# A change to a kernel

A Trainium2 kernel in raw Bass. Each change is traced through the code before it is run; then its result is given, and at the end why.

## The inputs

From the reference program:

~~~python
kernel_name = 'mk_flamingo_gated_d2_seqx_r4_308b7f'
~~~

The reference program's inputs, by name, type and shape:

~~~text
x: float32 [4, 512, 512]
ctx_1024: float32 [4, 512, 256]
fside_BxSx2_0: float32 [4, 512, 2]
g_xattn: float32 [2]
g_ffn: float32 [2]
L0_xattn_in_proj_w: float32 [512, 256]
L0_xattn_conv_w: float32 [512, 1, 4]
L0_xattn_conv_b: float32 [512]
L0_xattn_x_proj_w: float32 [48, 512]
L0_xattn_dt_proj_w: float32 [512, 16]
L0_xattn_dt_proj_b: float32 [512]
L0_xattn_A_log: float32 [512, 16]
L0_xattn_D: float32 [512]
L0_ffn_gate_w: float32 [512, 16]
L0_ffn_expert_bias: float32 [16]
L0_ffn_shared_gate_w: float32 [512, 256]
L0_ffn_shared_up_w: float32 [512, 256]
L0_ffn_shared_down_w: float32 [256, 512]
L0_ffn_experts_gate_up: float32 [16, 512, 512]
L0_ffn_experts_down: float32 [16, 256, 512]
L1_xattn_Wq: float32 [512, 512]
L1_xattn_Wkv: float32 [256, 1024]
L1_xattn_Wout: float32 [512, 512]
L1_xattn_bout: float32 [512]
L1_ffn_w1: float32 [2048, 512]
L1_ffn_w2: float32 [512, 2048]
~~~

## The kernel

This version passes the check below. Parts that the changes do not touch are left out, as marked.

~~~python
from contextlib import ExitStack
import numpy as np
import concourse.bass as bass
from concourse import mybir
F32 = mybir.dt.float32
BF16 = mybir.dt.bfloat16
I32 = mybir.dt.int32
U32 = mybir.dt.uint32
U8 = mybir.dt.uint8
ALU = mybir.AluOpType
ACT = mybir.ActivationFunctionType
AX = mybir.AxisListType
P = 128
B, L, D = 4, 512, 512
# ... lines 15 to 17 left out
TB = L // P
KD = D // P
KC = DC // P
E4 = D // P
NS = 16
R = 16
# ... lines 24 to 27 left out
def mamba(nc, x_sb, ident, tg, a, bc_dram):
    JOBS = 2 * E4
    STEPS = NS // 4
    with ExitStack() as ctx:
        def sb(name, shape, dt=F32):
            return ctx.enter_context(nc.sbuf_tensor("m_" + name, shape, dt))
        def sem(name):
            return ctx.enter_context(nc.semaphore("m_" + name))
        ctxT = sb("ctxT", [P, 2, KC, L])
        w_in = sb("w_in", [P, KC, D])
        w_xp = sb("w_xp", [P, E4, R + 2 * NS])
        w_dt = sb("w_dt", [R, D])
        conv_w = sb("conv_w", [P, E4, 4])
        conv_b = sb("conv_b", [P, E4])
        dt_b = sb("dt_b", [P, E4])
        negA = sb("negA", [P, E4 * NS])
# ... lines 44 to 47 left out
        rstd = sb("rstd", [P, NT])
        nmr = sb("nmr", [P, NT])
        xpad = sb("xpad", [P, E4, L + 3])
        conv = sb("conv", [P, E4, L])
        u = sb("u", [P, 2, E4, L])
# ... lines 53 to 59 stand in the diff
        bch = sb("bch", [P, 2, 2, 2, L])
        dA = sb("dA", [P, 2, 2, L])
# ... lines 62 to 68 stand in the diff
        pt = ctx.enter_context(nc.psum_tensor("m_t", [P, TB, P], F32))
        s_wld = sem("weights_loaded")
        s_ctx = [sem(f"ctx_loaded{i}") for i in range(2)]
        s_bc = [sem(f"bc_loaded{i}") for i in range(2)]
        s_bcst = sem("bc_stored")
# ... lines 74 to 80 left out
        s_xin = sem("inproj_done")
        s_xc = sem("inproj_copied")
        s_cv = sem("conv_steps")
        s_u = sem("u_ready")
        s_gate = sem("gate_ready")
# ... lines 86 to 91 stand in the diff
        s_l = sem("ln1p")
        s_q = sem("series_steps")
        s_m = sem("small_mask")
        s_pick = sem("picked")
        s_dt = sem("dt_ready")
        s_dtu = sem("dtu_ready")
        s_dA = sem("decay_ready")
        s_dbu = sem("input_ready")
        s_scan = sem("scanned")
        s_hc = sem("output_terms")
        s_y = sem("summed")
        s_y0 = sem("sum_started")
        s_g = sem("gated")
# ... lines 105 to 112 stand in the diff
            sp.dma_start(conv_w[:], a["conv_w"].rearrange("(t p) o k -> p t (o k)", p=P)).then_inc(s_wld, 16)
            sp.dma_start(conv_b[:], a["conv_b"]).then_inc(s_wld, 16)
            sp.dma_start(w_xp[:], a["xp_wT"].rearrange("(k p) e -> p k e", p=P)).then_inc(s_wld, 16)
            sp.dma_start(w_dt[:], a["dt_wT"]).then_inc(s_wld, 16)
            sp.dma_start(dt_b[:], a["dt_b"]).then_inc(s_wld, 16)
            sp.dma_start(negA[:].rearrange("p (t n) -> p t n", t=E4),
# ... lines 119 to 122 left out
                    sp.wait_ge(s_xin, E4 * (b - 1))
                sp.dma_start(ctxT[:, b % 2], a["ctxT"][:, b * L:(b + 1) * L].rearrange("(k p) l -> p k l", p=P))\
                    .then_inc(s_ctx[b % 2], 16)
            load_ctx(0)
# ... lines 127 to 133 stand in the diff
                def load_chunk(b, k, i, first):
                    c = b * 8 + i * 2 + k
                    if not first:
                        sp.wait_ge(s_dbu, c * E4 - E4)
                        sp.wait_ge(s_hc, c * E4 - E4)
                    for m in range(2):
                        src = bc_dram[b:b + 1, bass.ds(i * 4 + m * NS + k * 2, 2), :].rearrange(
                            "o k l -> o (k l)").partition_broadcast(P)
                        sp.dma_start(bch[:, k, m].rearrange("p s l -> p (s l)"), src).then_inc(s_bc[k], 16)
                if b == 0:
                    load_chunk(b, 0, 0, True)
                    load_chunk(b, 1, 0, True)
                    with sp.Fori(1, STEPS) as i:
                        for k in range(2):
                            load_chunk(b, k, i, False)
                else:
                    with sp.Fori(0, STEPS) as i:
                        for k in range(2):
                            load_chunk(b, k, i, False)
        @block.gpsimd
# ... lines 154 to 194 stand in the diff
            act.activation(negA[:], negA[:], ACT.Exp).then_inc(s_negA0, 1)
# ... lines 196 to 203 stand in the diff
                    act.wait_ge(s_xin, E4 * b + et + 1)
                    if b >= 1:
                        act.wait_ge(s_cv, 4 * (E4 * (b - 1) + et + 1))
                    act.activation(xpad[:, et, 3:3 + L], pp[et % 2][:], ACT.Copy).then_inc(s_xc, 1)
                if b >= 2:
# ... lines 209 to 268 stand in the diff
                dve.bn_stats(stats[:, t], x_sb[:, t]).then_inc(s_ln, 1)
            dve.wait_ge(s_ln, NT)
            for t in range(NT):
                dve.bn_aggr(mv[:, t], stats[:, t]).then_inc(s_ln, 1)
            dve.wait_ge(s_ln, 2 * NT)
            dve.tensor_scalar(rstd[:], mv[:, :, 1], EPS, None, ALU.add).then_inc(s_ln, 1)
            dve.wait_ge(s_sd, 1)
            dve.reciprocal(rstd[:], rstd[:]).then_inc(s_ln, 1)
            dve.wait_ge(s_ln, LN_RSTD)
            dve.scalar_tensor_tensor(nmr[:], mv[:, :, 0], -1.0, rstd[:], ALU.mult, ALU.mult).then_inc(s_ln, 1)
            dve.wait_ge(s_negA0, 1)
# ... lines 280 to 286 stand in the diff
                        dve.wait_ge(s_pick, b)
                    for k in range(4):
                        if k == 0:
                            dve.tensor_scalar(conv[:, et], xpad[:, et, 0:L], conv_w[:, et, 0:1], None, ALU.mult)\
                                .then_inc(s_cv, 1)
                        else:
# ... lines 293 to 386 stand in the diff
                        pe.wait_ge(s_xdc, b)
# ... lines 388 to 414 stand in the diff
                    if b >= 1:
# ... lines 416 to 436 stand in the diff
ST = 2 * NT + NE - 1
RING = 4
def moe(nc, x_sb, ident, tg, a, xg_dram, yg_dram, s_zero):
    with ExitStack() as ctx:
        def sb(name, shape, dt=F32):
            return ctx.enter_context(nc.sbuf_tensor("e_" + name, shape, dt))
        def sem(name):
            return ctx.enter_context(nc.semaphore("e_" + name))
        xn = sb("xn", [P, NT, D])
# ... lines 446 to 448 left out
        rstd = sb("rstd", [P, NT])
        nmr = sb("nmr", [P, NT])
        w_gate = sb("w_gate", [P, KD, NE])
        bias = sb("bias", [P, NE])
# ... lines 453 to 456 left out
        ws2 = sb("ws2", [P, KF, D])
        w1 = sb("w1", [P, RING, KD, 2 * F])
        w2 = sb("w2", [P, RING, KF, D])
        xg = sb("xg", [P, 2, D])
# ... lines 461 to 512 left out
        s_y = sem("down_done")
# ... lines 514 to 522 left out
        def _(sp):
            sp.dma_start(w_gate[:], a["gate_w"].rearrange("(k p) e -> p k e", p=P)).then_inc(s_w, 16)
            sp.dma_start(bias[:], a["ex_bias"].partition_broadcast(P)).then_inc(s_w, 16)
# ... lines 526 to 530 left out
            def load_expert(e, r):
                sp.dma_start(w1[:, r], a["ex_gu"][bass.ds(e, 1)].rearrange("o (k p) f -> p (o k) f", p=P))\
                    .then_inc(s_wl[r], 16)
                sp.dma_start(w2[:, r], a["ex_dn"][bass.ds(e, 1)].rearrange("o (k p) f -> p (o k) f", p=P))\
                    .then_inc(s_wl[r], 16)
            def ready(r, turn):
                sp.wait_ge(s_wl[r], turn * 32)
# ... lines 538 to 543 left out
            with sp.Fori(1, NE // RING) as i:
                for r in range(RING):
                    sp.wait_ge(s_y, sp.value_load(ends[0:1, bass.ds(i * RING + (r - RING), 1)], min_val=NT,
                                                  max_val=NT + ST))
                    load_expert(i * RING + r, r)
                    if r >= 1:
                        ready(r - 1, i + 1)
                ready(RING - 1, i + 1)
# ... lines 552 to 558 stand in the diff
                                            bass.IndirectOffsetOnAxis(ap=slot[:, k, t:t + 1], axis=0),
                                            xn[:, t, :], None).then_inc(s_sct, 16)
            def store(j, par):
                pool.wait_ge(s_yc, j + 1 + NT)
                pool.dma_start(yg_dram[bass.ds(j, 1)].rearrange("o p d -> (o p) d"), yo[:, par])\
                    .then_inc(s_yst[par], 16)
            with pool.Fori(0, ST // 2) as i:
                for par in range(2):
                    store(i * 2 + par, par)
            store(ST - 1, 0)
            pool.wait_ge(s_yst[0], 16 * (ST - ST // 2))
            pool.wait_ge(s_yst[1], 16 * (ST // 2))
            for t in range(NT):
                if t >= 2:
                    pool.wait_ge(s_cmb, 2 * (t - 1))
                for k in range(2):
                    pool.indirect_dma_start(yk[:, t % 2, k, :], None, yg_dram.rearrange("j p d -> (j p) d"),
                                            bass.IndirectOffsetOnAxis(ap=slot[:, k, t:t + 1], axis=0))\
                        .then_inc(s_gat[t % 2], 16)
        def silu_step(act, n, par):
            act.wait_ge(s_gu, n + 1)
            act.activation(sg[:, par], pgu[par][:, 0:F], ACT.Silu).then_inc(s_sg, 1)
        @block.scalar
        def _(act):
            act.wait_ge(s_ln, LN_VAR)
            act.activation(rstd[:], rstd[:], ACT.Sqrt).then_inc(s_sd, 1)
# ... lines 585 to 597 left out
            def tile(j, par, more=True):
                act.wait_ge(s_xt, NT + 1 + j)
                act.wait_ge(s_gu, NT + j - 1)
                act.activation(xgT[:, par], pxt[par][:], ACT.Copy).then_inc(s_xtc, 1)
                if more:
                    load(j + 2, par)
            def silu(j, par):
                act.wait_ge(s_hm, NT + j - 1)
                silu_step(act, NT + j, par)
# ... lines 607 to 621 left out
        def _(dve):
            for t in range(NT):
                dve.bn_stats(stats[:, t], x_sb[:, t]).then_inc(s_ln, 1)
# ... lines 625 to 628 left out
            dve.tensor_scalar(rstd[:], mv[:, :, 1], EPS, None, ALU.add).then_inc(s_ln, 1)
            dve.wait_ge(s_sd, 1)
            dve.reciprocal(rstd[:], rstd[:]).then_inc(s_ln, 1)
            dve.wait_ge(s_ln, LN_RSTD)
            dve.scalar_tensor_tensor(nmr[:], mv[:, :, 0], -1.0, rstd[:], ALU.mult, ALU.mult).then_inc(s_ln, 1)
# ... lines 634 to 674 left out
            dve.tensor_scalar(ends[:], cnt[:, 1], float(NT), None, ALU.add).then_inc(s_ej, 1)
# ... lines 676 to 697 left out
            def hidden_copy(n, par):
                dve.wait_ge(s_ht, n + 1)
                if not (isinstance(n, int) and n < 2):
                    dve.wait_ge(s_y, n - 1)
                dve.tensor_copy(hT[:, par], pht[:, 2 * par:2 * par + 2]).then_inc(s_htc, 1)
            def shared_out(t):
                dve.wait_ge(s_y, t + 1)
# ... lines 705 to 713 left out
            def step_dve(i2, m, first=False):
# ... lines 715 to 717 left out
                dve.wait_ge(s_y, NT + j)
# ... lines 719 to 728 left out
            dve.wait_ge(s_y, NT + ST)
            dve.wait_ge(s_yst[0], 16 * (ST // 2))
            dve.tensor_copy(yo[:, 0], pyo[0][:]).then_inc(s_yc, 1)
            for t in range(NT):
                dve.wait_ge(s_gat[t % 2], 32 * (t // 2 + 1))
                for k in range(2):
                    if k == 1:
                        dve.wait_ge(s_cmb, 2 * t + 1)
                    dve.scalar_tensor_tensor(x_sb[:, t], yk[:, t % 2, k], wk[:, k, t:t + 1], x_sb[:, t],
                                             ALU.mult, ALU.add).then_inc(s_cmb, 1)
# ... lines 739 to 745 left out
        def _(pe):
# ... lines 747 to 763 left out
            def turn(n, par):
                pe.wait_ge(s_hm, n + 1)
                if not (isinstance(n, int) and n < 2):
                    pe.wait_ge(s_htc, n)
                for k in range(KF):
                    last = pe.transpose(pht[:, 2 * par + k], hm[:, par, k * P:(k + 1) * P], ident[:])
                last.then_inc(s_ht, 1)
            def down(n, rhs, par):
# ... lines 772 to 776 left out
                last.then_inc(s_y, 1)
# ... lines 778 to 785 left out
            pe.matmul(prt[:, 1].rearrange("p t e -> p (t e)"), tri[:, 1], member[:].rearrange("p t e -> p (t e)"),
                      start=True, stop=True, skip_group_check=True).then_inc(s_cnt, 1)
# ... lines 788 to 810 left out
            def step(i, m, before, e, last=False):
                turn(NT + i * 2 + (m - 1), (m - 1) % 2)
                routed_up(i * 2 + m, m % 2, e)
                if not last:
                    fetch(i * 2 + (m + 1), (m + 1) % 2, (i + (m + 1) // 2) * 16 + 16)
                routed_down(i * 2 + (m - 1), (m - 1) % 2, before)
# ... lines 817 to 831 left out
NH, HD = 32, 16
# ... lines 833 to 841 left out
def attention_inputs(nc, x_sb, ident, a, qk_dram, v_dram):
    ITEMS = 2 * KD
    N = B * ITEMS
    with ExitStack() as ctx:
        def sb(name, shape, dt=F32):
            return ctx.enter_context(nc.sbuf_tensor("q_" + name, shape, dt))
        def sem(name):
            return ctx.enter_context(nc.semaphore("q_" + name))
        stats = sb("stats", [P, NT, 6])
        mv = sb("mv", [P, NT, 2])
        rstd = sb("rstd", [P, NT])
# ... lines 853 to 959 left out
        def _(act):
            act.wait_ge(s_ln, LN_VAR)
            act.activation(rstd[:], rstd[:], ACT.Sqrt).then_inc(s_sd, 1)
            act.wait_ge(s_one, 1)
            for t in range(NT):
# ... lines 965 to 967 left out
                act.activation(va[:, t % 2, :, 0:HD], pv[t % 2][:], ACT.Copy).then_inc(s_vc, 1)
# ... lines 969 to 976 left out
            def steps(i, m):
# ... lines 978 to 985 left out
                if it := at(i, m, 2):
# ... lines 987 to 990 left out
                    act.activation(parts[:, r, 0], qr[:, r], ACT.Copy).then_inc(s_p1, 1)
                if it := at(i, m, 3):
                    n, r = it[0] * ITEMS + it[1], it[1] % 4
                    act.wait_ge(s_r1, n + 1)
                    act.activation(parts[:, r, 1], r1[:, r], ACT.Copy).then_inc(s_p2, 1)
            run(act, steps, 3)
        @block.vector
        def _(dve):
            for t in range(NT):
                dve.bn_stats(stats[:, t], x_sb[:, t]).then_inc(s_ln, 1)
# ... lines 1001 to 1004 left out
            dve.tensor_scalar(rstd[:], mv[:, :, 1], EPS, None, ALU.add).then_inc(s_ln, 1)
            dve.wait_ge(s_sd, 1)
            dve.reciprocal(rstd[:], rstd[:]).then_inc(s_ln, 1)
            dve.wait_ge(s_ln, LN_RSTD)
            dve.scalar_tensor_tensor(nmr[:], mv[:, :, 0], -1.0, rstd[:], ALU.mult, ALU.mult).then_inc(s_ln, 1)
            for b in range(B):
# ... lines 1011 to 1013 left out
                dve.tensor_scalar(ang[:, 0, cols], pw[b % 2][:], float(np.pi / 2), None, ALU.add).then_inc(s_ar, 1)
# ... lines 1015 to 1093 left out
def attention(nc, ident, identb, a, qk_dram, v_dram, m_dram, at_dram, wo, bo, w1, s_last):
    RG = 4
    with ExitStack() as ctx:
        def sb(name, shape, dt=F32):
            return ctx.enter_context(nc.sbuf_tensor("a_" + name, shape, dt))
        def sem(name):
            return ctx.enter_context(nc.semaphore("a_" + name))
# ... lines 1101 to 1130 left out
        s_t = sem("scores_by_key")
        s_e = sem("exps")
# ... lines 1133 to 1181 left out
            def step(i, r):
                if inside(i, r + 3):
                    load_qk(i, r + 3)
                if inside(i, r + 1):
                    load_v(i, r + 1)
                    if after(i, r, 1):
                        maxima(i, r + 1)
# ... lines 1189 to 1210 left out
            def step(i, r):
                g, r2 = no(i, r), r % 2
                repeat(i, r)
                pool.wait_ge(s_a, g + 1)
                for j in range(G4):
                    dst = at_dram.rearrange("b (h d) t -> (b h) d t", d=HD)[bass.ds(g * G4 + j, 1)]
                    pool.dma_start(dst.rearrange("o d t -> (o d) t"), an[32 * j:32 * j + HD, r2])\
                        .then_inc(s_o[r2], 16)
# ... lines 1219 to 1243 left out
            def step(i, r):
                for h in range(G4):
                    exps(i, r, h)
                    if h == 0 and after(i, r, 1) and inside(i, r + 1):
                        copy_max(i, r + 1)
                if after(i, r, 1):
                    copy_values(i, r - 1)
# ... lines 1251 to 1290 left out
            def step(i, r):
                for h in range(G4):
                    if inside(i, r + 2):
                        maxes(i, r + 2, h)
                    if h == 1 and after(i, r, 2):
                        recip(i, r - 2)
                    if h == 2 and after(i, r, 2):
                        normalise(i, r - 2)
                if inside(i, r + 2):
                    split(i, r + 2)
# ... lines 1301 to 1309 left out
        def _(pe):
# ... lines 1311 to 1323 left out
            def turn(i, r):
                g = no(i, r)
                pe.wait_ge(s_n, g * 4 + 4)
                if after(i, r, 1):
                    pe.wait_ge(s_mc, g)
                if after(i, r, 4):
                    pe.wait_ge(s_a, g - 3)
                pe.transpose(pmt, m3[:, r % 2].rearrange("p a c -> p (a c)"), identb[:]).then_inc(s_mt, 1)
            def by_key(i, r, h, kt):
# ... lines 1333 to 1335 left out
                if h >= 1 or kt >= 2 or after(i, r, 1):
                    pe.wait_ge(s_e, g * 16 + (h * TB + kt - 1))
                pe.matmul(pst[kt % 2][:], ks[0:KM, ring, h, kt * P:(kt + 1) * P], qs[0:KM, ring, h],
                          start=True, stop=True).then_inc(s_t, 1)
            def values(i, r, kt):
                g, ring = no(i, r), r % RG
                if kt == 0:
                    pe.wait_ge(s_lv[ring], (i + r // RG) * 16 + 16)
                    pe.wait_ge(s_e, g * 16 + 16)
# ... lines 1345 to 1352 left out
            def denominators(i, r):
                g = no(i, r)
                pe.wait_ge(s_pc, g + 1)
                pe.wait_ge(s_mc, min(g + 4, NG) if isinstance(g, int) else g + 4)
# ... lines 1357 to 1368 left out
            def step(i, r):
                for h in range(G4):
                    for kt in range(TB):
                        by_key(i, r, h, kt)
                        if kt == 1 and after(i, r, 1):
                            values(i, r - 1, h)
                        if kt % 2 == 0 and inside(i, r + 2):
                            scores(i, r + 2, h, kt // 2)
                    if h == 0 and after(i, r, 1) and inside(i, r + 1):
                        turn(i, r + 1)
                    if h == 1 and after(i, r, 2):
                        denominators(i, r - 2)
                    if h == 2 and after(i, r, 2):
                        spread(i, r - 2)
# ... lines 1383 to 1396 left out
def attention_out_and_ffn(nc, x_sb, ident, identb, tg, a, wo, bo, w1, s_w, at_dram, out):
    with ExitStack() as ctx:
        def sb(name, shape, dt=F32):
            return ctx.enter_context(nc.sbuf_tensor("f_" + name, shape, dt))
        def sem(name):
            return ctx.enter_context(nc.semaphore("f_" + name))
# ... lines 1403 to 1413 left out
        rstd = sb("rstd", [P, NT])
# ... lines 1415 to 1441 left out
        s_q = sem("weight_rounding")
# ... lines 1443 to 1479 left out
        def _(sp):
# ... lines 1481 to 1486 left out
            with sp.Fori(0, NT) as t:
                sp.wait_ge(s_x, t + 1)
                sp.dma_start(out.rearrange("(t p) d -> t p d", p=P)[bass.ds(t, 1)].rearrange("o p d -> (o p) d"),
                             x_sb[:, bass.ds(t, 1), :].rearrange("p o d -> p (o d)")).then_inc(s_o, 16)
            sp.wait_ge(s_o, 16 * NT)
        @block.gpsimd
        def _(pool):
# ... lines 1494 to 1497 left out
            for t in range(NT):
                pool.tensor_tensor(x_sb[:, t], x_sb[:, t], bo[:], ALU.add).then_inc(s_xb, 1)
        @block.scalar
        def _(act):
# ... lines 1502 to 1509 left out
            for n, (w, wq) in enumerate(((w1, w1q), (w2, w2q))):
                act.activation(w[:], w[:], ACT.Identity, scale=rms[:, n:n + 1], bias=magic[:, 0:1]).then_inc(s_q, 1)
                act.wait_ge(s_q, 2 * n + 1)
                act.activation(wq[:], w[:], ACT.Sign, bias=magic[:, 1:2]).then_inc(s_q, 1)
# ... lines 1514 to 1517 left out
            def scale(b):
# ... lines 1519 to 1522 left out
            def copy_x(b):
                for t in range(b * TB, (b + 1) * TB):
                    act.wait_ge(s_xt, t + 1)
                    act.activation(xqT[:, :, t * P:(t + 1) * P],
                                   pht[:, KH // 2 * (t % 2):KH // 2 * (t % 2) + KD], ACT.Copy).then_inc(s_xtc, 1)
            act.wait_ge(s_ln, SEQ * B)
            act.activation(rstd[:], rstd[:], ACT.Sqrt).then_inc(s_lsd, 1)
# ... lines 1530 to 1537 left out
            def step(i, r):
                t, v, u = i * 2 + r, i * 2 + (r - 1), i * 2 + (r - 2)
                if has(i, r, 2):
                    act.wait_ge(s_ht, u + 1)
                    if has(i, r, 4):
                        act.wait_ge(s_dn, u - 1)
                    act.activation(hqT[:, r], pht[:], ACT.Copy).then_inc(s_htc, 1)
                if has(i, r, 1):
                    act.wait_ge(s_a2, v * 5 + 4)
                    act.activation(h[:, 1 - r], h[:, 1 - r], ACT.Identity, scale=sc2[:, 1 - r], bias=magic[:, 0:1])\
                        .then_inc(s_v, 1)
                if has(i, r, 0):
                    for c in range(2):
                        act.wait_ge(s_c1, t + 1)
                        act.wait_ge(s_up, t * 2 + (c + 1))
                        if c == 0 and has(i, r, 2):
                            act.wait_ge(s_hq, t - 1)
                        act.activation(h[:, r, c * 2 * L:(c + 1) * 2 * L], pup[c][:].rearrange("p a l -> p (a l)"),
                                       ACT.Gelu, scale=c1r[:, r:r + 1]).then_inc(s_h, 1)
            run(act, step, 2)
        @block.vector
        def _(dve):
# ... lines 1560 to 1562 left out
            def add(t):
                dve.wait_ge(s_po, t + 1)
                dve.wait_ge(s_xb, t + 1)
                dve.scalar_tensor_tensor(x_sb[:, t], pdn[t % 2][:], tg[:, 0:1], x_sb[:, t], ALU.mult, ALU.add)\
                    .then_inc(s_xa, 1)
            def weight_rms():
                dve.wait_ge(s_ms, 1)
                dve.tensor_scalar(sd[:], pup[0][:, 0, 0:2], 1.0 / (D * FF), EPS, ALU.mult, ALU.max).then_inc(s_k, 1)
# ... lines 1571 to 1575 left out
            def variance(b):
                tiles = range(b * TB, (b + 1) * TB)
                dve.wait_ge(s_xa, (b + 1) * TB)
                for t in tiles:
                    dve.bn_stats(stats[:, t], x_sb[:, t]).then_inc(s_ln, 1)
# ... lines 1581 to 1585 left out
                dve.tensor_scalar(rstd[:, cols], mv[:, cols, 1], EPS, None, ALU.add).then_inc(s_ln, 1)
# ... lines 1587 to 1615 left out
            dve.reciprocal(rstd[:], rstd[:]).then_inc(s_inv, 1)
            dve.wait_ge(s_inv, 1)
            dve.scalar_tensor_tensor(nmr[:], mv[:, :, 0], -1.0, rstd[:], ALU.mult, ALU.mult).then_inc(s_inv, 1)
# ... lines 1619 to 1625 left out
            def step(i, r):
# ... lines 1627 to 1635 left out
                if has(i, r, 2):
                    dve.wait_ge(s_dn, u + 1)
                    xt = x_sb[:, bass.ds(u, 1), :].rearrange("p o d -> p (o d)")
                    dve.scalar_tensor_tensor(xt, pdn[r][:], c2[:, r], xt, ALU.mult, ALU.add).then_inc(s_x, 1)
# ... lines 1640 to 1658 left out
        def _(pe):
# ... lines 1660 to 1682 left out
            def step(i, r):
                t, u = i * 2 + r, i * 2 + (r - 2)
                if has(i, r, 2):
                    pe.wait_ge(s_hq, u + 1)
                    if has(i, r, 3):
                        pe.wait_ge(s_htc, u)
                    for k in range(KH):
                        last = pe.transpose(pht[:, k], hq[:, r, k * P:(k + 1) * P], identb[:])
                    last.then_inc(s_ht, 1)
                if has(i, r, 0):
                    for c in range(2):
                        if has(i, r, 1):
                            pe.wait_ge(s_h, t * 2 + (c - 1))
                        for q in range(2):
                            f = (2 * c + q) * L
                            for k in range(KD):
                                last = pe.matmul(pup[c][:, q], xqT[:, k, bass.ds(t * P, P)], w1q[:, k, f:f + L],
                                                 start=(k == 0), stop=(k == KD - 1))
                        last.then_inc(s_up, 1)
                if has(i, r, 2):
                    pe.wait_ge(s_htc, u + 1)
                    if has(i, r, 4):
                        pe.wait_ge(s_x, u - 1)
                    for k in range(KH):
                        last = pe.matmul(pdn[r][:], hqT[:, r, k], w2q[:, k], start=(k == 0), stop=(k == KH - 1))
                    last.then_inc(s_dn, 1)
            run(pe, step, 2)
def build(nc, a, out):
    def dram(name, shape, dt=F32):
        return nc.dram_tensor(name, shape, dt, kind="Internal").ap()
    bc_dram = dram("bc_dram", (B, 2 * NS, L))
    xg_dram = dram("xg_dram", (ST, P, D))
    yg_dram = dram("yg_dram", (ST, P, D))
    qk_dram = dram("qk_dram", (2, 3, B, KD, P, L), BF16)
    v_dram = dram("v_dram", (NG, P, TB, G4 * VW))
    m_dram = dram("m_dram", (NG, 3 * G4 * TB, P), BF16)
    at_dram = dram("at_dram", (B, D, L))
    with ExitStack() as ctx:
        x_sb = ctx.enter_context(nc.sbuf_tensor("x_sb", [P, NT, D], F32))
# ... lines 1722 to 1728 stand in the diff
        with nc.Block() as block:
            @block.gpsimd
# ... lines 1731 to 1738 stand in the diff
                sp.dma_start(tg[:, 2:4], a["g_ffn"].partition_broadcast(P)).then_inc(s_x, 16)
                sp.dma_start(ident[:], a["ident"]).then_inc(s_x, 16)
                sp.dma_start(x_sb[:], a["x"].rearrange("(t p) d -> p t d", p=P)).then_inc(s_x, 16)
            @block.scalar
            def _(act):
                act.wait_ge(s_x, 64)
                act.activation(tg[:], tg[:], ACT.Tanh)
                act.activation(identb[:], ident[:], ACT.Copy)
        mamba(nc, x_sb, ident, tg[:, 0:1], a, bc_dram)
        moe(nc, x_sb, ident, tg[:, 2:3], a, xg_dram, yg_dram, s_zero)
        mark = ctx.enter_context(nc.semaphore("first_after_moe"))
        with nc.Block() as block:
            @block.gpsimd
            def _(pool):
                pool.sem_clear(range(s_zero.num + 1, mark.num))
        attention_inputs(nc, x_sb, ident, a, qk_dram, v_dram)
        wo = ctx.enter_context(nc.sbuf_tensor("wo_sb", [P, KD, D], F32))
        bo = ctx.enter_context(nc.sbuf_tensor("bo_sb", [P, D], F32))
        w1 = ctx.enter_context(nc.sbuf_tensor("w1_sb", [P, KD, FF], F32))
        s_last = ctx.enter_context(nc.semaphore("last_weights_loaded"))
        attention(nc, ident, identb, a, qk_dram, v_dram, m_dram, at_dram, wo, bo, w1, s_last)
        attention_out_and_ffn(nc, x_sb, ident, identb, tg[:, 1:4:2], a, wo, bo, w1, s_last, at_dram, out)
def laid_out(z):
    def cols(v):
        return v.reshape(E4, P).T
    return {
        "x": z["x"].reshape(T, D),
# ... lines 1766 to 1791 left out
def constants():
    f = np.arange(P)
    d = f % HD
    half = HD // 4
# ... lines 1796 to 1823 left out
~~~

## The check

Each version is built for the chip and then run in the instruction-level simulator with its race detector on. The run must end, and the outputs must be finite and agree with the reference within bounds. A version can fail by a data race, a semaphore race, a deadlock, NaN or inf, wrong values, a read of memory that it has not written, or a refusal by the build. The simulator fills memory that was never written with NaN and refuses most reads of bytes that still belong to an earlier tile. The race detector takes semaphore waits and drains, with what follows from them, as order. Queue order serves between TensorE's matmuls and transposes, except in the row-tile case below; on another engine it does not order a compute instruction's write after an earlier compute instruction's read, whatever the distance. It also counts as data races, when nothing orders them, two engines on one PSUM bank and 32-partition quadrant, reads included; two matmuls from different row tiles of one tiling mode into one bank and quadrant; and two Pool instructions in which different Q7 cores both read or both write the same 16 partitions, the cores being counted from each operand's start partition. A wait on an engine's compute instruction covers its earlier compute instructions. Most reads of SBUF or PSUM bytes last written under another tensor's name are refused, padding included.

## Change 1, to the kernel above

~~~diff
--- before.py
+++ after.py
@@ -53,7 +53,7 @@
         dt = sb("dt", [P, 2, E4, L])
         dtu = sb("dtu", [P, 2, E4, L])
         gate = sb("gate", [P, 2, TB, L])
-        xdbl = sb("xdbl", [R + 2 * NS, 2, L])
+        xdbl = sb("xdbl", [R + 2 * NS, L])
         ee = sb("ee", [P, E4, L])
         ll = sb("ll", [P, E4, L])
         small = sb("small", [P, E4, L], U8)
@@ -62,7 +62,7 @@
         dBu = sb("dBu", [P, 2, 2, L])
         hs = sb("hs", [P, 2, 2, L])
         hc = sb("hc", [P, 2, 2, L])
-        ty = sb("ty", [P, 2, L])
+        ty = sb("ty", [P, E4, L])
         py = [ctx.enter_context(nc.psum_tensor(f"m_y{i}", [P, L], F32)) for i in range(E4)]
         pp = [ctx.enter_context(nc.psum_tensor(f"m_p{i}", [P, L], F32)) for i in range(2)]
         px = ctx.enter_context(nc.psum_tensor("m_x", [P, L], F32))
@@ -86,6 +86,7 @@
         s_xd = sem("xdbl_done")
         s_xdc = sem("xdbl_copied")
         s_dtp = sem("dt_product")
+        s_dtx = sem("dt_sums")
         s_abs = sem("dt_abs")
         s_rel = sem("dt_relu")
         s_e = sem("exp_neg_abs")
@@ -105,8 +106,9 @@
         s_t = sem("transposed")
         s_add = sem("added")
         block = ctx.enter_context(nc.Block())
-        def job0(b):
-            return b * STEPS * JOBS
+        HALVES = NS // 2
+        def job(b, q, et):
+            return (b * HALVES + q) * E4 + et
         @block.sync
         def _(sp):
             sp.dma_start(w_in[:], a["in_wT"].rearrange("(k p) e -> p k e", p=P)).then_inc(s_wld, 16)
@@ -127,7 +129,7 @@
             load_ctx(1)
             for b in range(B):
                 sp.wait_ge(s_xdc, b + 1)
-                sp.dma_start(bc_dram[b], xdbl[R:R + 2 * NS, b % 2, :]).then_inc(s_bcst, 16)
+                sp.dma_start(bc_dram[b], xdbl[R:R + 2 * NS, :]).then_inc(s_bcst, 16)
                 sp.wait_ge(s_bcst, 16 * (b + 1))
                 if b + 2 < B:
                     load_ctx(b + 2)
@@ -154,41 +156,24 @@
         def _(pool):
             pool.memset(xpad[:, :, 0:3], 0.0).then_inc(s_pad, 1)
             pool.memset(dA[:], 0.0).then_inc(s_dz, 1)
-            def prep_b(b):
-                p = b % 2
-                pool.wait_ge(s_e, b + 1)
-                if b >= 1:
-                    pool.wait_ge(s_pick, b)
-                pool.tensor_scalar(small[:], ee[:], 1.0 / 32, None, ALU.is_lt).then_inc(s_m, 1)
-                pool.wait_ge(s_pick, b + 1)
-                pool.tensor_tensor(dt[:, p], dt[:, p], ll[:], ALU.add).then_inc(s_dt, 1)
+            def prepare(b):
                 pool.wait_ge(s_dt, b + 1)
-                pool.tensor_tensor(dtu[:, p], dt[:, p], u[:, p], ALU.mult).then_inc(s_dtu, 1)
-            def step(b, i):
-                for k in range(2):
-                    pool.wait_ge(s_bc[k], (i + b * STEPS) * 32 + 32)
-                    for et in range(E4):
-                        n = (i + b * STEPS) * JOBS + k * E4 + et
-                        if not (b == 0 and isinstance(i, int) and i == 0 and k == 0 and et < 2):
-                            pool.wait_ge(s_scan, n - 1)
-                        pool.tensor_tensor(dBu[:, et % 2], bch[:, k, 0],
-                                           dtu[:, b % 2, et].unsqueeze(1).broadcast_to([P, 2, L]),
-                                           ALU.mult).then_inc(s_dbu, 1)
-            prep_b(0)
+                pool.tensor_tensor(dtu[:, b % 2], dt[:, b % 2], u[:, b % 2], ALU.mult).then_inc(s_dtu, 1)
+            def half(b, q):
+                k = q % 2
+                pool.wait_ge(s_bc[k], (b * STEPS + q // 2) * 32 + 32)
+                for et in range(E4):
+                    n = job(b, q, et)
+                    if n >= 2:
+                        pool.wait_ge(s_scan, n - 1)
+                    pool.tensor_tensor(dBu[:, et % 2], bch[:, k, 0],
+                                       dtu[:, b % 2, et].unsqueeze(1).broadcast_to([P, 2, L]),
+                                       ALU.mult).then_inc(s_dbu, 1)
             for b in range(B):
-                if b == 0:
-                    pool.wait_ge(s_dtu, 1)
-                    step(b, 0)
-                    with pool.Fori(1, 2) as i:
-                        step(b, i)
-                else:
-                    pool.wait_ge(s_dtu, b + 1)
-                    with pool.Fori(0, 2) as i:
-                        step(b, i)
-                with pool.Fori(2, STEPS) as i:
-                    step(b, i)
-                if b + 1 < B:
-                    prep_b(b + 1)
+                prepare(b)
+                pool.wait_ge(s_dtu, b + 1)
+                for q in range(HALVES):
+                    half(b, q)
         @block.scalar
         def _(act):
             act.wait_ge(s_wld, 16 * 8)
@@ -196,8 +181,7 @@
             act.wait_ge(s_ln, LN_VAR)
             act.activation(rstd[:], rstd[:], ACT.Sqrt).then_inc(s_sd, 1)
             act.wait_ge(s_pad, 1)
-            def prep_a(b):
-                p = b % 2
+            def project(b):
                 if b == 0:
                     act.wait_ge(s_ln, LN_READY)
                 for et in range(E4):
@@ -209,60 +193,53 @@
                     act.wait_ge(s_g, E4 * (b - 1))
                 for t in range(TB):
                     n = b * TB + t
-                    act.activation(gate[:, p, t], x_sb[:, n], ACT.Silu, scale=rstd[:, n:n + 1],
+                    act.activation(gate[:, b % 2, t], x_sb[:, n], ACT.Silu, scale=rstd[:, n:n + 1],
                                    bias=nmr[:, n:n + 1]).then_inc(s_gate, 1)
+            def silu(b):
                 if b >= 2:
                     act.wait_ge(s_y0, E4 * (b - 1))
                 for et in range(E4):
                     act.wait_ge(s_cv, 4 * (E4 * b + et + 1))
-                    act.activation(u[:, p, et], conv[:, et], ACT.Silu, bias=conv_b[:, et:et + 1]).then_inc(s_u, 1)
+                    act.activation(u[:, b % 2, et], conv[:, et], ACT.Silu, bias=conv_b[:, et:et + 1]).then_inc(s_u, 1)
+            def copy_xdbl(b):
                 act.wait_ge(s_xd, b + 1)
-                if b >= 2:
-                    act.wait_ge(s_bcst, 16 * (b - 1))
-                    act.wait_ge(s_dtp, E4 * (b - 1))
-                act.activation(xdbl[:, p, :], px[0:R + 2 * NS, :], ACT.Copy).then_inc(s_xdc, 1)
-            def prep_b(b):
-                for et in range(E4):
-                    act.wait_ge(s_dtp, E4 * b + et + 1)
-                    if b >= 1 and et == 0:
-                        act.wait_ge(s_m, b)
-                        act.wait_ge(s_q, 4 * b)
-                    act.activation(ee[:, et], pp[et % 2][:], ACT.Abs, bias=dt_b[:, et:et + 1]).then_inc(s_abs, 1)
-                act.wait_ge(s_abs, E4 * (b + 1))
+                if b >= 1:
+                    act.wait_ge(s_bcst, 16 * b)
+                    act.wait_ge(s_dtp, E4 * b)
+                act.activation(xdbl[:], px[0:R + 2 * NS, :], ACT.Copy).then_inc(s_xdc, 1)
+            def logs(b):
+                act.wait_ge(s_dtx, E4 * (b + 1))
+                if b >= 1:
+                    act.wait_ge(s_pick, b)
+                    act.wait_ge(s_dt, b)
+                act.activation(ee[:], dt[:, b % 2], ACT.Abs).then_inc(s_abs, 1)
+                act.wait_ge(s_abs, b + 1)
                 act.activation(ee[:], ee[:], ACT.Exp, scale=-1.0).then_inc(s_e, 1)
                 act.wait_ge(s_e, b + 1)
-                if b >= 1:
-                    act.wait_ge(s_dt, b)
                 act.activation(ll[:], ee[:], ACT.Ln, bias=1.0).then_inc(s_l, 1)
-            def step(b, i):
-                for k in range(2):
-                    for et in range(E4):
-                        n = (i + b * STEPS) * JOBS + k * E4 + et
-                        if not (b == 0 and isinstance(i, int) and i == 0 and k == 0 and et < 2):
-                            act.wait_ge(s_scan, n - 1)
-                        for m in range(2):
-                            last = act.activation(dA[:, et % 2, m, 1:L], dt[:, b % 2, et, 1:L], ACT.Exp,
-                                                  scale=negA[:, bass.ds(i * 4 + (et * NS + k * 2 + m), 1)])
-                        last.then_inc(s_dA, 1)
-            prep_a(0)
-            prep_b(0)
+            def half(b, q):
+                i, k = q // 2, q % 2
+                for et in range(E4):
+                    n = job(b, q, et)
+                    if n >= 2:
+                        act.wait_ge(s_scan, n - 1)
+                    for m in range(2):
+                        c = et * NS + i * 4 + k * 2 + m
+                        last = act.activation(dA[:, et % 2, m, 1:L], dt[:, b % 2, et, 1:L], ACT.Exp,
+                                              scale=negA[:, c:c + 1])
+                    last.then_inc(s_dA, 1)
+            project(0)
+            silu(0)
+            copy_xdbl(0)
+            logs(0)
             act.wait_ge(s_negA, 1)
             act.wait_ge(s_dz, 1)
             for b in range(B):
                 act.wait_ge(s_dt, b + 1)
-                if b == 0:
-                    step(b, 0)
-                    with act.Fori(1, 2) as i:
-                        step(b, i)
-                else:
-                    with act.Fori(0, 2) as i:
-                        step(b, i)
-                if b + 1 < B:
-                    prep_a(b + 1)
-                with act.Fori(2, STEPS) as i:
-                    step(b, i)
-                if b + 1 < B:
-                    prep_b(b + 1)
+                for q in range(HALVES):
+                    half(b, q)
+                    if b + 1 < B and q in (1, 3, 4, 5):
+                        {1: project, 3: silu, 4: copy_xdbl, 5: logs}[q](b + 1)
         @block.vector
         def _(dve):
             for t in range(NT):
@@ -280,7 +257,7 @@
             dve.tensor_scalar(negA[:], negA[:], -1.0, None, ALU.mult).then_inc(s_negA, 1)
             for et in range(E4):
                 dve.tensor_scalar(diagD[:, et], ident[:], Dcol[:, et:et + 1], None, ALU.mult).then_inc(s_diag, 1)
-            def prep_a(b):
+            def convolve(b):
                 for et in range(E4):
                     dve.wait_ge(s_xc, E4 * b + et + 1)
                     if b >= 1 and et == 0:
@@ -293,94 +270,90 @@
                             dve.wait_ge(s_cv, 4 * (E4 * b + et) + k)
                             dve.scalar_tensor_tensor(conv[:, et], xpad[:, et, k:k + L], conv_w[:, et, k:k + 1],
                                                      conv[:, et], ALU.mult, ALU.add).then_inc(s_cv, 1)
-            def prep_b(b):
+            def dt_sums(b):
+                for et in range(E4):
+                    dve.wait_ge(s_dtp, E4 * b + et + 1)
+                    dve.tensor_scalar(dt[:, b % 2, et], pp[et % 2][:], dt_b[:, et:et + 1], None, ALU.add)\
+                        .then_inc(s_dtx, 1)
+            def softplus(b):
                 p = b % 2
-                for et in range(E4):
-                    dve.wait_ge(s_abs, E4 * b + et + 1)
-                    dve.tensor_scalar(dt[:, p, et], pp[et % 2][:], dt_b[:, et:et + 1], 0.0, ALU.add, ALU.max)\
-                        .then_inc(s_rel, 1)
                 dve.wait_ge(s_e, b + 1)
                 dve.wait_ge(s_u, E4 * (b + 1))
                 dve.tensor_scalar(conv[:], ee[:], -0.25, None, ALU.mult).then_inc(s_q, 1)
+                dve.tensor_scalar(dt[:, p], dt[:, p], 0.0, None, ALU.max).then_inc(s_rel, 1)
                 for k, c in enumerate((1.0 / 3, -0.5, 1.0)):
                     dve.wait_ge(s_q, 4 * b + k + 1)
                     dve.scalar_tensor_tensor(conv[:], conv[:], c, ee[:], ALU.add, ALU.mult).then_inc(s_q, 1)
+                    if k == 0:
+                        dve.tensor_scalar(small[:], ee[:], 1.0 / 32, None, ALU.is_lt).then_inc(s_m, 1)
                 dve.wait_ge(s_q, 4 * b + 4)
                 dve.wait_ge(s_m, b + 1)
                 dve.wait_ge(s_l, b + 1)
                 dve.copy_predicated(ll[:], small[:], conv[:]).then_inc(s_pick, 1)
-            def scan(b, i, k, et):
-                n = (i + b * STEPS) * JOBS + k * E4 + et
+                dve.wait_ge(s_rel, b + 1)
+                dve.wait_ge(s_pick, b + 1)
+                dve.tensor_tensor(dt[:, p], dt[:, p], ll[:], ALU.add).then_inc(s_dt, 1)
+            def scan(b, q, et):
+                n = job(b, q, et)
                 dve.wait_ge(s_dA, n + 1)
                 dve.wait_ge(s_dbu, n + 1)
-                if not (b == 0 and isinstance(i, int) and i == 0 and k == 0 and et < 2):
+                if n >= 2:
                     dve.wait_ge(s_hc, n - 1)
                 dve.tensor_tensor_scan(hs[:, et % 2].rearrange("p s l -> p (s l)"),
                                        dA[:, et % 2].rearrange("p s l -> p (s l)"),
                                        dBu[:, et % 2].rearrange("p s l -> p (s l)"), 0.0, ALU.mult, ALU.add)\
                     .then_inc(s_scan, 1)
-            def terms(b, i, k, et):
-                n = (i + b * STEPS) * JOBS + k * E4 + et
+            def terms(b, q, et):
+                n = job(b, q, et)
                 dve.wait_ge(s_scan, n + 1)
-                if not (b == 0 and isinstance(i, int) and i == 0 and k == 0 and et < 2):
+                if n >= 2:
                     dve.wait_ge(s_y, n - 1)
-                dve.tensor_tensor(hc[:, et % 2], hs[:, et % 2], bch[:, k, 1], ALU.mult).then_inc(s_hc, 1)
-            def step(b, i):
-                jobs = [(k, et) for k in range(2) for et in range(E4)]
-                scan(b, i, *jobs[0])
-                for m in range(1, JOBS):
-                    scan(b, i, *jobs[m])
-                    terms(b, i, *jobs[m - 1])
-                terms(b, i, *jobs[-1])
-            def finish(b):
+                dve.tensor_tensor(hc[:, et % 2], hs[:, et % 2], bch[:, q % 2, 1], ALU.mult).then_inc(s_hc, 1)
+            def half(b, q):
                 for et in range(E4):
-                    dve.wait_ge(s_y, (b + 1) * STEPS * JOBS - E4 + et + 1)
-                    dve.wait_ge(s_gate, TB * (b + 1))
-                    if E4 * b + et >= 2:
-                        dve.wait_ge(s_t, E4 * b + et - 1)
-                    dve.tensor_tensor(ty[:, et % 2], py[et][:], gate[:, b % 2, et], ALU.mult).then_inc(s_g, 1)
+                    scan(b, q, et)
                     if et >= 1:
-                        add(b, et - 1)
-                add(b, E4 - 1)
+                        terms(b, q, et - 1)
+                terms(b, q, E4 - 1)
+            def gate_sums(b):
+                dve.wait_ge(s_gate, TB * (b + 1))
+                for et in range(E4):
+                    dve.wait_ge(s_y, job(b, HALVES - 1, et) + 1)
+                    if b >= 1 and et == 0:
+                        dve.wait_ge(s_t, E4 * b)
+                    dve.tensor_tensor(ty[:, et], py[et][:], gate[:, b % 2, et], ALU.mult).then_inc(s_g, 1)
             def add(b, et):
                 dve.wait_ge(s_t, E4 * b + et + 1)
                 xv = x_sb[:, b * TB:(b + 1) * TB, et * P:(et + 1) * P]
                 dve.scalar_tensor_tensor(xv, pt[:], tg[:, 0:1], xv, ALU.mult, ALU.add).then_inc(s_add, 1)
-            prep_a(0)
-            prep_b(0)
+            convolve(0)
+            dt_sums(0)
+            softplus(0)
             for b in range(B):
-                if b == 0:
-                    step(b, 0)
-                    with dve.Fori(1, 2) as i:
-                        step(b, i)
-                else:
-                    with dve.Fori(0, 2) as i:
-                        step(b, i)
-                if b + 1 < B:
-                    prep_a(b + 1)
-                with dve.Fori(2, STEPS) as i:
-                    step(b, i)
-                finish(b)
-                if b + 1 < B:
-                    prep_b(b + 1)
+                for q in range(HALVES):
+                    half(b, q)
+                    if b >= 1 and 1 <= q <= E4:
+                        add(b - 1, q - 1)
+                    if b + 1 < B and q in (2, 5, 6):
+                        {2: convolve, 5: dt_sums, 6: softplus}[q](b + 1)
+                gate_sums(b)
+            for et in range(E4):
+                add(B - 1, et)
         @block.tensor
         def _(pe):
             pe.wait_ge(s_wld, 16 * 8)
-            def prep_a(b):
+            def project(b):
                 pe.wait_ge(s_ctx[b % 2], 16 * (b // 2 + 1))
                 for et in range(E4):
-                    if b == 0 and et >= 2:
-                        pe.wait_ge(s_xc, et - 1)
-                    if b >= 1:
-                        if et < 2:
-                            pe.wait_ge(s_abs, E4 * b)
-                            pe.wait_ge(s_rel, E4 * b)
-                        else:
-                            pe.wait_ge(s_xc, E4 * b + et - 1)
+                    if b >= 1 and et < 2:
+                        pe.wait_ge(s_dtx, E4 * b)
+                    if et >= 2:
+                        pe.wait_ge(s_xc, E4 * b + et - 1)
                     for k in range(KC):
                         last = pe.matmul(pp[et % 2][:], w_in[:, k, et * P:(et + 1) * P], ctxT[:, b % 2, k],
                                          start=(k == 0), stop=(k == KC - 1))
                     last.then_inc(s_xin, 1)
+            def project_u(b):
                 for et in range(E4):
                     pe.wait_ge(s_u, E4 * b + et + 1)
                     if b >= 1 and et == 0:
@@ -388,27 +361,32 @@
                     last = pe.matmul(px[0:R + 2 * NS, :], w_xp[:, et], u[:, b % 2, et], start=(et == 0),
                                      stop=(et == E4 - 1))
                 last.then_inc(s_xd, 1)
-            def prep_b(b):
-                pe.wait_ge(s_xdc, b + 1)
+            def dt_product(b, et):
+                if et == 0:
+                    pe.wait_ge(s_xdc, b + 1)
+                    pe.wait_ge(s_xc, E4 * (b + 1))
+                if et >= 2:
+                    pe.wait_ge(s_dtx, E4 * b + et - 1)
+                pe.matmul(pp[et % 2][:], w_dt[:, et * P:(et + 1) * P], xdbl[0:R, :], start=True,
+                          stop=True).then_inc(s_dtp, 1)
+            def half(b, q):
                 for et in range(E4):
-                    if et < 2:
-                        pe.wait_ge(s_xc, E4 * (b + 1))
-                    else:
-                        pe.wait_ge(s_abs, E4 * b + et - 1)
-                        pe.wait_ge(s_rel, E4 * b + et - 1)
-                    pe.matmul(pp[et % 2][:], w_dt[:, et * P:(et + 1) * P], xdbl[0:R, b % 2, :], start=True,
-                              stop=True).then_inc(s_dtp, 1)
-            def step(b, i):
-                for k in range(2):
-                    for et in range(E4):
-                        n = (i + b * STEPS) * JOBS + k * E4 + et
-                        pe.wait_ge(s_hc, n + 1)
-                        for m in range(2):
-                            last = pe.matmul(py[et][:], ident[:], hc[:, et % 2, m], start=False, stop=True,
-                                             skip_group_check=True)
-                        last.then_inc(s_y, 1)
-            prep_a(0)
-            prep_b(0)
+                    pe.wait_ge(s_hc, job(b, q, et) + 1)
+                    for m in range(2):
+                        last = pe.matmul(py[et][:], ident[:], hc[:, et % 2, m], start=False, stop=True,
+                                         skip_group_check=True)
+                    last.then_inc(s_y, 1)
+            def turn(b, et):
+                pe.wait_ge(s_g, E4 * b + et + 1)
+                if E4 * b + et >= 1:
+                    pe.wait_ge(s_add, E4 * b + et)
+                for t in range(TB):
+                    last = pe.transpose(pt[:, t, :], ty[:, et, t * P:(t + 1) * P], ident[:])
+                last.then_inc(s_t, 1)
+            project(0)
+            project_u(0)
+            for et in range(E4):
+                dt_product(0, et)
             pe.wait_ge(s_diag, E4)
             for b in range(B):
                 for et in range(E4):
@@ -416,21 +394,20 @@
                         pe.wait_ge(s_g, E4 * (b - 1) + et + 1)
                     pe.matmul(py[et][:], diagD[:, et], u[:, b % 2, et], start=True, stop=True,
                               skip_group_check=True).then_inc(s_y0, 1)
-                with pe.Fori(0, 2) as i:
-                    step(b, i)
-                if b + 1 < B:
-                    prep_a(b + 1)
-                with pe.Fori(2, STEPS) as i:
-                    step(b, i)
-                for et in range(E4):
-                    pe.wait_ge(s_g, E4 * b + et + 1)
-                    if E4 * b + et >= 1:
-                        pe.wait_ge(s_add, E4 * b + et)
-                    for t in range(TB):
-                        last = pe.transpose(pt[:, t, :], ty[:, et % 2, t * P:(t + 1) * P], ident[:])
-                    last.then_inc(s_t, 1)
-                if b + 1 < B:
-                    prep_b(b + 1)
+                for q in range(HALVES):
+                    half(b, q)
+                    if b >= 1 and q < E4:
+                        turn(b - 1, q)
+                    if b + 1 < B:
+                        if q == 1:
+                            project(b + 1)
+                        elif q == 3:
+                            project_u(b + 1)
+                        elif q in (4, 5):
+                            dt_product(b + 1, 2 * q - 8)
+                            dt_product(b + 1, 2 * q - 7)
+            for et in range(E4):
+                turn(B - 1, et)
 NE = 16
 F = 256
 KF = F // P
@@ -552,7 +529,7 @@
         @block.gpsimd
         def _(pool):
             pool.wait_ge(s_slot, 1)
-            pool.wait_ge(s_zero, 16)
+            pool.wait_ge(s_zero, 32)
             for k in range(2):
                 for t in range(NT):
                     pool.indirect_dma_start(xg_dram.rearrange("j p d -> (j p) d"),
@@ -1722,7 +1699,7 @@
         ident = ctx.enter_context(nc.sbuf_tensor("ident_sb", [P, P], F32))
         identb = ctx.enter_context(nc.sbuf_tensor("identb_sb", [P, P], BF16))
         tg = ctx.enter_context(nc.sbuf_tensor("tg_sb", [P, 4], F32))
-        zeros = ctx.enter_context(nc.sbuf_tensor("zeros_sb", [P, D], F32))
+        zeros = ctx.enter_context(nc.sbuf_tensor("zeros_sb", [P, D // 2], F32))
         s_x = ctx.enter_context(nc.semaphore("x_loaded"))
         s_z = ctx.enter_context(nc.semaphore("zeros_set"))
         s_zero = ctx.enter_context(nc.semaphore("slots_zeroed"))
@@ -1731,8 +1708,9 @@
             def _(pool):
                 pool.memset(zeros[:], 0.0).then_inc(s_z, 1)
                 pool.wait_ge(s_z, 1)
-                pool.dma_start(xg_dram.rearrange("j p d -> p j d"),
-                               zeros[:].unsqueeze(1).broadcast_to([P, ST, D])).then_inc(s_zero, 16)
+                for c in range(2):
+                    pool.dma_start(xg_dram.rearrange("j p d -> p j d")[:, :, c * D // 2:(c + 1) * D // 2],
+                                   zeros[:].unsqueeze(1).broadcast_to([P, ST, D // 2])).then_inc(s_zero, 16)
             @block.sync
             def _(sp):
                 sp.dma_start(tg[:, 0:2], a["g_xattn"].partition_broadcast(P)).then_inc(s_x, 16)
~~~

### Trace

1. The diff, in order.
 - `xdbl` loses its batch axis (4096 to 2048 bytes). `ty` goes from two to four slots (4096 to 8192).
 - `s_dtx` is added. `job0` becomes `job(b, q, et)`, and SP stores `xdbl[R:R + 2 * NS, :]`.
 - Pool: `prep_b` becomes `prepare`; the loops are unrolled into `half`. The `small` mask and the `dt + ll` add leave Pool.
 - ACT: split into `project`, `silu`, `copy_xdbl`, `logs`, placed after q = 1, 3, 4, 5. `Abs` now reads `dt`, not `pp`.
 - DVE: `convolve`, `dt_sums`, `softplus` after q = 2, 5, 6; `add` for batch b-1 after q = 1..4; `gate_sums` at the batch end.
 - PE: `project`, `project_u`, `dt_product`, with `turn` delayed into the next batch.
 - `zeros` is halved to 256 columns, two DMAs fill `xg_dram`, and the wait becomes `s_zero` 32.

2. Job numbers. HALVES = 8, so n = (8b+q)*4+et; b=1, q=3, et=2 gives 46. The old form (i+4b)*8+4k+et with i=1, k=1 gives 46 too. In `half`, `c = et * NS + i * 4 + k * 2 + m` matches the old slice, and SP's rows `i * 4 + m * NS + k * 2` are unchanged. SP waits for `c * E4 - E4`, which is every job through chunk c-2, the last user of that `bch` slot. Pool's wait `(b * STEPS + q // 2) * 32 + 32` gives 32 at (0,0) and 512 at (3,7), equal to 16 loads of 32 per slot.

3. Is single-buffered `xdbl` overwritten early? `copy_xdbl(b)` waits for `s_bcst` 16*b and `s_dtp` 4*b. At b=1 these are 16 and 4: batch 0's store has landed and all four `dt_product` reads are over. SP's next store waits for `s_xdc`, which follows that copy, so no later increment can satisfy the ACT wait in place of the intended one. Ordered on both sides.

4. PSUM bank pair `pp`. `project(1)` waits for `s_dtx` 4 before slots 0 and 1, and for `s_xc` 5 and 6 before et 2 and 3. `dt_product(1,0)` waits for `s_xc` 8, so every ACT copy is done; et=2 waits for `s_dtx` 5, the DVE read of slot 0. `dt_sums` waits for `s_dtp`. ACT no longer reads `pp` during the dt phase, and the `s_dtx` waits cover DVE's read, so removing the `s_abs` and `s_rel` waits loses nothing. `px` is guarded by `pe.wait_ge(s_xdc, b)`.

5. Chain `dt`, `ee`, `ll`, `conv`, `small`.
 - `logs` waits for `s_dtx` 4(b+1) before `Abs`. DVE's `max` in place follows `s_e`, which follows `Abs` and carries back the ordering of DVE's own `dt_sums` writes.
 - `ee` and `ll` are rewritten after `s_pick` b and `s_dt` b; `s_pick` comes after all readers of `ee`, including the mask and, through `s_l`, ACT's `Ln`.
 - Does DVE rewrite `small` while its own earlier `copy_predicated` could still be reading? Queue order would not serve. The preceding `dve.wait_ge(s_e, b + 1)` comes from `logs(b)`, which waited for `s_pick` b, so there is a semaphore path.
 - `conv` in `softplus` follows `s_u`; `s_q` 4b+1..4b+4 orders the polynomial. The final add waits for `s_rel` and `s_pick`.

6. Slots across batches. `dt_sums(2)` writes `dt` slot 0 in batch 1 after DVE scans waited on batch 1's `s_dA` and `s_dbu`, hence after ACT's and Pool's batch-0 reads. Pool's write of `dtu` slot 0 in `prepare(2)` follows its own batch-0 reads; its `s_scan` waits in batch 1 pass through scans that waited on those `s_dbu`, which closes the same-engine hazard. `silu(2)` has `s_y0` 4 for PE, and the scan chain for Pool's `u` read. `gate` slot 0 waits for `s_g` 4.

7. Scan ring. At n=4, `scan` waits for `s_hc` 3, covering terms of job 2, the last reader of `hs` slot 0. `terms` waits for `s_y` n-1, covering PE job n-2. `dA` and `dBu` wait for `s_scan` n-1. No own term is awaited before it is issued: at et=2, s_hc 4q+1 is reached because `terms` et=0 precedes it.

8. `ty`, `pt`, `py`. `gate_sums(1)` waits at et=0 for `s_t` 4, covering all four earlier transposes. It reads `py[et]` after job (b,7,et). The next diagonal matmul waits for `s_g` for that bank. `turn` waits for every earlier `s_add`, so DVE's read of the `pt` bank is over. `add` touches tiles of batch b-1, whose ACT gate reads preceded `gate_sums` through `s_gate`.

9. Could the delayed work form a cycle? Batch 1:
 - PE q=0: half, `turn(0,0)`. PE q=1: half, then `turn(0,1)` waits for `s_add` 1, which DVE issues after its own half 1; that half needs only PE's first jobs of half 1.
 - `project(2)` needs ACT copies after ACT half 1; DVE half 2 and `convolve(2)` come later.
 - PE q=3: `turn(0,3)` needs DVE `add(0,2)` after half 3; `project_u(2)` needs ACT `silu`, after `convolve` at DVE q=2.
 - PE q=4 needs `copy_xdbl`, after ACT half 4. PE q=5: `dt_product` et=2 needs `dt_sums` et=0, after DVE half 5, whose terms require only PE halves already reached.
 - ACT `logs(2)` needs `dt_sums`; DVE half 6 needs ACT half 6 after it; `softplus` then has `s_e`. SP's store needs `s_xdc`, and its chunk loads need only older jobs.
 - The tail alternates `turn(3,et)` with `add(3,et)`: `s_t` 13, `s_add` 13, up to 16. No cycle.

10. Zeroing. Columns are 0:256 and 256:512, with broadcast [128, 47, 256], all from bytes Pool memsets and waits for. Two increments total 32 and the scatter waits for 32, the full count.

11. Space. Net growth is +2048 (4096 - 2048) for mamba and -1024 for `zeros`. Summing printed tensors with the natural shapes of the hidden four (`Dcol`, `diagD`, `stats`, `mv`) gives about 200240 bytes plus 6144 per KC. DC is left out; KC = 2 would give 212528 against the SBUF page's roughly 208 KiB (212992), fitting narrowly. The total cannot be settled from the printed lines. PSUM stays at 4+2+1+1 = 8 banks.

12. Operands. DVE may write the U8 mask in SBUF, and `tensor_scalar` reads one PSUM input with an SBUF scalar. ACT `Abs` from SBUF is legal.

13. Weighing. Every moved access found a wait. The riskiest new accesses are the single `xdbl`, closed by `act.wait_ge(s_bcst, 16 * b)` and `act.wait_ge(s_dtp, E4 * b)`, and the rewritten `small`, closed through `s_e`. The remaining doubt is space. The forecast is a pass.

Verdict before the run: it passes the check (chance of passing: 86 in 100).

### Result

The version passed the check.

## Why change 1 passed

A near version deadlocked:

~~~text
DeadlockException: Deadlock detected!
simulate(): machine quiescent with 15 timeline(s) still parked — deadlock:
  Core 0: ACT waits for PE, PE waits for DVE, DVE waits for ACT.
  The program has branches, so an instruction said to be still to come may never run.
  Core 0: ACT is stuck at I-712 (EventSemaphore, just before kernel.py:191): m_inproj_done (Sem116) is 4 and must be >= 5. PE I-2493 (Matmult, kernel.py:355) would add 1, but comes 4 instructions after I-2488, where PE is stuck; 11 more instructions would add to it.
[cut]
~~~

From that version to this one:

~~~diff
--- before.py
+++ after.py
@@ -315,6 +315,5 @@
                     if et >= 1:
                         terms(b, q, et - 1)
-                    elif q >= 1:
-                        terms(b, q - 1, E4 - 1)
+                terms(b, q, E4 - 1)
             def gate_sums(b):
                 dve.wait_ge(s_gate, TB * (b + 1))
@@ -338,5 +337,4 @@
                     if b + 1 < B and q in (2, 5, 6):
                         {2: convolve, 5: dt_sums, 6: softplus}[q](b + 1)
-                terms(b, HALVES - 1, E4 - 1)
                 gate_sums(b)
             for et in range(E4):
~~~

The schedule is most exposed where side work sits between halves. In batch 0, ACT runs `project` after half 1 and waits `s_xin` >= 5. PE reaches `project(1)` only after its own half 1, whose last job waits `pe.wait_ge(s_hc, job(b, q, et) + 1)`, that is `s_hc` >= 8. DVE supplies that count with the closing `terms(b, q, E4 - 1)` of the same half, needing only `s_scan` 8 and `s_y` 6, so nothing from ACT's half 2.

The near version postponed that call with `elif q >= 1:` to the next half, behind `scan(b, q, 0)`. For half 2 that scan waits `s_dA` >= 9, which ACT gives only after `project`. This is the message's ring: ACT stuck at `m_inproj_done` 4, needing 5, waits for PE; PE waits for DVE; DVE waits for ACT. The part of the message shown does not print PE's and DVE's semaphores; `s_hc` and `s_dA` are likely.

The rule comes from the code: each engine's queue runs in order, so a half's last increment must be issued before any wait on work that another engine places behind side work which itself needs that increment. The remaining shared buffers hold through waits, most of which the trace lists.

The trace in hindsight. Step 9 decided it by walking the interleaved side work and finding no cycle. It walked batch 1 and the tail rather than batch 0, where the near version stopped, and it never quoted `terms(b, q, E4 - 1)` in `half`, the line that keeps PE's half independent of ACT's next one. Step 13 named `xdbl` and `small` as riskiest instead.

Step 11 rested on left-out lines: shapes of four tensors and a guessed KC of 2. Its sum recounts to 200240 plus 6144 per KC, 212528 at KC = 2; the pass settles that the build found space. The pass also settles its waits in the simulator only; a chip run is not run.

To carry over. When side work is placed between the halves of a software pipeline across engines, check that each half's last result is issued before the producer's next wait, because a result deferred past that wait can close a ring through the engine that does the side work.
